# A change to a kernel

A Trainium2 kernel in raw Bass. Each change is traced through the code before it is run; then its result is given, and at the end why.

## The inputs

From the reference program:

~~~python
kernel_name = 'mk_gps_d2_gnn_r16_cf0e25'
~~~

The reference program's inputs, by name, type and shape:

~~~text
x: float32 [3125, 256]
src: int32 [100000]
dst: int32 [100000]
edge_weight: float32 [100000]
L0_gnn_eps: float32 [1]
L0_gnn_W1: float32 [256, 512]
L0_gnn_b1: float32 [512]
L0_gnn_W2: float32 [512, 256]
L0_gnn_b2: float32 [256]
L0_gnn_gamma: float32 [256]
L0_gnn_beta: float32 [256]
L0_mix_t: float32 [4]
L0_mix_w_qkv: float32 [256, 384]
L0_mix_mem_kv: float32 [2, 4, 32, 4]
L0_mix_w_out: float32 [128, 256]
L0_mix_b_out: float32 [256]
L0_mix_g_out: float32 [256]
L0_mix_g_pre: float32 [256]
L0_ffn_Wg: float32 [8, 256]
L0_ffn_bg: float32 [8]
L0_ffn_W1: float32 [8, 1024, 256]
L0_ffn_b1: float32 [8, 1024]
L0_ffn_W2: float32 [8, 256, 1024]
L0_ffn_b2: float32 [8, 256]
L1_gnn_W1: float32 [256, 256]
L1_gnn_b1: float32 [256]
L1_gnn_W2: float32 [256, 256]
L1_gnn_b2: float32 [256]
L1_mix_w_qkv: float32 [1536, 256]
L1_mix_w_out: float32 [256, 512]
L1_mix_b_out: float32 [256]
L1_ffn_Wr: float32 [256, 8]
L1_ffn_W1s: float32 [256, 1024]
L1_ffn_b1s: float32 [1024]
L1_ffn_W2s: float32 [1024, 256]
L1_ffn_b2s: float32 [256]
L1_ffn_W1p: float32 [8, 256, 1024]
L1_ffn_b1p: float32 [8, 1024]
L1_ffn_W2p: float32 [8, 1024, 256]
L1_ffn_b2p: float32 [8, 256]
~~~

## The kernel

This version passes the check below. Parts that the changes do not touch are left out, as marked.

~~~python
from contextlib import ExitStack
import concourse.bass as bass
from concourse import mybir
F32 = mybir.dt.float32
I32 = mybir.dt.int32
BF16 = mybir.dt.bfloat16
F32R = mybir.dt.float32r
U32 = mybir.dt.uint32
ALU = mybir.AluOpType
ACT = mybir.ActivationFunctionType
AX = mybir.AxisListType.X
N = 3125
D = 256
T = 25
NP = T * 128
LAST = N - (T - 1) * 128
LANES = 16
SETS = 7
STEPS = 7
ET = SETS * LANES * STEPS
BANDS = 5
BW = NP // BANDS
CW = BW // 2
BLK = NP * 128
ZEROED = (4, 8, 12, 15, 19, 22, 25)
READY = (1, 2, 4, 5, 6)
NSLOT = 32
TS = 256
HID = 1024
P1 = 2 * HID + 8
P2 = 8 * D + D
ENGINES = ("pe", "dve", "act", "pool", "sp")
def flat(waits):
    out = []
    for w in waits:
        if isinstance(w, list):
            out += flat(w)
        elif w is not None:
            out.append(w)
    return out
class Plan:
    def __init__(self, sem):
        self.sem = sem
        self.q = {e: [] for e in ENGINES}
        self.count = {}
        self.handles = {}
    def bump(self, name, by):
        if name not in self.handles:
            self.handles[name] = self.sem(name)
        self.count[name] = self.count.get(name, 0) + by
        return (name, self.count[name])
    def do(self, en, fn, *waits, inc=True):
        tok = self.bump("s_" + en, 1) if inc else None
        self.q[en].append((flat(waits), fn, "s_" + en if inc else None, 1))
        return tok
    def dma(self, en, slot, out, in_, *waits, **kw):
        tok = self.bump("d_" + slot, 16)
        self.q[en].append((flat(waits), lambda e: e.dma_start(out, in_, **kw), "d_" + slot, 16))
        return tok
    def raw_dma(self, en, slot, fn, *waits):
        tok = self.bump("d_" + slot, 16)
        self.q[en].append((flat(waits), fn, "d_" + slot, 16))
        return tok
    def code(self, en, fn, *waits):
        self.q[en].append((flat(waits), fn, None, 0))
    def emit(self, en, e):
        seen = {}
        for waits, fn, s, by in self.q[en]:
            need = {}
            for name, v in waits:
# ... lines 71 to 78 left out
class Ring:
    def __init__(self, bufs):
        self.bufs = bufs
        self.free = [[] for _ in bufs]
        self.held = [False] * len(bufs)
        self.i = -1
    def take(self):
        n = len(self.bufs)
        self.i = next(i % n for i in range(self.i + 1, self.i + 1 + n) if not self.held[i % n])
        self.held[self.i] = True
        return self.i, self.bufs[self.i], self.free[self.i]
    def give(self, i, *toks):
        self.held[i] = False
        self.free[i] = list(toks)
    def after(self, *toks):
        for f in self.free:
            f += flat(toks)
    def last(self):
        return flat(self.free)
def gps_kernel(nc, a, out):
    ctx = ExitStack()
    with ctx:
        at = {}
        def sb(name, shape, dt=F32):
            at[name] = nc.sbuf_base
            return ctx.enter_context(nc.sbuf_tensor(name, shape, dt))
        def rounded(name, n):
            return nc.alloc_sbuf_tensor_at(name + "_r", [128, n], F32R, offset=at[name])
        def dram(name, shape):
            return nc.dram_tensor(name, shape, F32, kind="Internal").ap()
        P = Plan(lambda name: ctx.enter_context(nc.semaphore(name)))
        do, dma = P.do, P.dma
        A = dram("adj", (NP * NP + LANES * 128, 2))
        AW = dram("adjw", (BANDS * T, 128, BW))
        YS = dram("ys", (NSLOT * TS, D))
        YO = dram("yo", (NSLOT * TS, D))
        X = sb("X", [128, T, D])
        XN = sb("XN", [128, T, D])
        XT = sb("XT", [128, 2, NP])
        H = sb("H", [128, 2, NP])
        WB = sb("WB", [128, 2 * (P1 + P2)])
        W1B = [WB[:, i * P1:(i + 1) * P1] for i in range(2)]
        W2B = [WB[:, 2 * P1 + i * P2:2 * P1 + (i + 1) * P2] for i in range(2)]
        ABUF = [WB[:, i * 2 * BW:(i + 1) * 2 * BW] for i in range(4)]
        CBUF = [WB[:, (8 + i) * BW:(9 + i) * BW] for i in range(3)]
        WBr, XNr = rounded("WB", 8 * BW), rounded("XN", T * D)
        SPLIT = [WBr[:, i * 2 * BW:(i + 1) * 2 * BW] for i in range(4)]
        RAW = [WB[:, (8 + i) * BW:(9 + i) * BW] for i in range(4)]
        DR = sb("DR", [128, NP])
        R1 = sb("R1", [128, 2, 8 * TS])
        SC = sb("SC", [128, 4, 512])
        CB = sb("CB", [128, 128 * 4 + 8 + 1 + 32 + 2 + LANES + 2])
# ... lines 131 to 136 left out
        wa = sb("wa", [128, 2048])
        wb_ = sb("wb_", [128, 2048])
        w1 = wa[:, 0:1024].rearrange("p (c n) -> p c n", c=2)
        w2 = wa[:, 1024:2048].rearrange("p (c n) -> p c n", c=4)
# ... lines 141 to 150 left out
        rows = sb("rows", [128, 3 * D + 8])
# ... lines 152 to 154 left out
        bankt = [ctx.enter_context(nc.psum_tensor(f"bank{i}", [128, 512], F32)) for i in range(8)]
        B = Ring([b[:, :] for b in bankt])
# ... lines 157 to 166 left out
        SW = 2 * LANES * STEPS
# ... lines 168 to 176 left out
        t_x = [dma("act", "x0", X[:, 0:T - 1, :], a["x"][0:(T - 1) * 128, :].rearrange("(t p) d -> p t d", p=128)),
               dma("act", "x1", X[0:LAST, T - 1, :], a["x"][(T - 1) * 128:N, :], tz)]
        def cload(name, dst, src):
            return dma("act", name, dst, src)
        t_g = [cload("w_w1", w1, a["g_w1"].rearrange("(c p) n -> p c n", p=128)),
# ... lines 182 to 203 left out
        zt = []
        def fill(view, src):
            zt.append(dma("sp", f"z{len(zt) % 8}", view, src, t_zero, t_diag, zt[-8] if len(zt) >= 8 else None))
        t_band = []
# ... lines 208 to 220 left out
        td = do("dve", lambda e: e.tensor_copy(dstf[:, 1:ET + 1], dsti), t_edge)
# ... lines 222 to 232 left out
        tw2 = do("dve", lambda e: e.tensor_copy(wc[:, :, 4], order.to_broadcast([128, ET])), t_cb)
        SP_ = SETS * STEPS
# ... lines 235 to 255 left out
        bi, bk, fr = B.take()
# ... lines 257 to 315 left out
        def scatter_all(e):
# ... lines 317 to 319 left out
            def wait(toks):
                for name, v in flat([toks]):
                    e.wait_ge(P.handles[name], v)
            def steps(one_at_a_time):
                if one_at_a_time:
                    wait(t_band[-1])
                for b in range(SETS):
                    if not one_at_a_time:
                        wait(t_band[ZEROED[b] - 1])
                    for s in range(STEPS):
# ... lines 330 to 332 left out
                        for l in range(LANES):
                            if s:
                                e.wait_ge(lane[l], 16 * n)
                            if one_at_a_time and (s or l):
                                e.wait_ge(lane[(l - 1) % LANES], 16 * (n + 1) if l else 16 * n)
                            c = n * LANES + l
                            e.indirect_dma_start(
# ... lines 340 to 358 left out
        rstd = small[:, 300:325]
        def rsqrt_of(dst, src, *waits, add=0.0, mul=1.0, low=None):
            if low is None:
                t = do("dve", lambda e: e.tensor_scalar(dst, src, mul, add, ALU.mult, ALU.add), *waits)
                t = do("act", lambda e: e.sqrt(dst, dst), t)
            else:
                t = do("act", lambda e: e.sqrt(dst, src), *waits)
                t = do("dve", lambda e: e.tensor_scalar(dst, dst, low, None, ALU.max), t)
            return do("dve", lambda e: e.reciprocal(dst, dst), t)
        def norm(waits, free):
            st = [do("dve", lambda e, t=t: e.bn_stats(st6[:, t, :], X[:, t, :]), waits) for t in range(T)]
            st = [do("dve", lambda e, t=t: e.bn_aggr(mv[:, t, :], st6[:, t, :]), st[t]) for t in range(T)]
            tr = rsqrt_of(rstd, mv[:, :, 1], st[-1], add=1e-5)
            return [do("dve", lambda e, t=t: e.tensor_scalar(XN[:, t, :], X[:, t, :], mv[:, t, 0:1], rstd[:, t:t + 1],
                                                             ALU.subtract, ALU.mult), tr, free) for t in range(T)]
        def turn(tn, free):
            done = []
            for c in range(2):
# ... lines 377 to 389 left out
        tt = turn(tn, [])
        qkw = 385
        qk_hi = R1[:, 1, 0:3 * qkw]
        QK = [WB[:, t * qkw:(t + 1) * qkw] if t < 22 else qk_hi[:, (t - 22) * qkw:(t - 21) * qkw] for t in range(T)]
# ... lines 394 to 399 left out
        yob = [sb(f"yo{i}", [128, 2, D]) for i in range(2)]
# ... lines 401 to 442 left out
        bi, bk, fr = B.take()
        t = do("pe", lambda e, bk=bk: e.transpose(bk[:, 0:128], km, ident), fr, t, t_cb)
        k2 = small[:, 904:906]
        ta = do("dve", lambda e, bk=bk: e.tensor_reduce(k2[:, 0:1], bk[:, 0:128], AX, ALU.max), t)
        B.give(bi, ta)
        tb = do("dve", lambda e: e.tensor_reduce(k2[:, 1:2], memk, AX, ALU.max), t_mem)
        t = do("dve", lambda e: e.tensor_tensor(k2[:, 0:1], k2[:, 0:1], k2[:, 1:2], ALU.max), ta, tb)
        t = do("dve", lambda e: e.tensor_scalar(km, ident, k2[:, 0:1], None, ALU.mult), t)
        bi, bk, fr = B.take()
# ... lines 452 to 467 left out
        bi, bk, fr = B.take()
# ... lines 469 to 478 left out
        bi, bk, fr = B.take()
# ... lines 480 to 482 left out
        bi, bk, fr = B.take()
# ... lines 484 to 489 left out
        to, tsq = [], None
        s2, r2 = small[:, 906:931], small[:, 931:956]
        for t in range(T):
# ... lines 493 to 502 left out
            B.give(bi, t1)
            tsq = do("act", lambda e, o=o, t=t: e.activation(so, o, ACT.Square, accum_out=s2[:, t:t + 1]), t1, tsq)
            to.append(t1)
        tr2 = rsqrt_of(r2, s2, tsq, low=1e-12)
        tr2 = do("dve", lambda e: e.tensor_scalar(r2, r2, 16.0, None, ALU.mult), tr2)
        tx = []
        for t in range(T):
            o = QK[t][:, 128:384] if t >= 2 else SC[:, t, 0:D]
            t1 = do("dve", lambda e, o=o, t=t: e.scalar_tensor_tensor(o, o, r2[:, t:t + 1], gout0, ALU.mult, ALU.mult), tr2)
            t2 = do("dve", lambda e, t=t: e.tensor_tensor(X[:, t, :], X[:, t, :], XN[:, t, :], ALU.add), tn[-1])
            tx.append(do("dve", lambda e, o=o, t=t: e.tensor_tensor(X[:, t, :], X[:, t, :], o, ALU.add), t1, t2))
        t_mix0 = [tx[-1], tsq]
        w1r, w2r, ablk, wblk = Ring(W1B), Ring(W2B), Ring(ABUF), Ring(CBUF)
        adj = A[0:NP * NP, :].rearrange("(b s d) k -> s b (d k)", s=NP, d=128)
        t_aw = []
        def count_pass(op, t_op, evac, after):
            outs = []
            nb = T // BANDS
            for band in range(BANDS):
                banks = [B.take() for _ in range(4)]
                for st in range(T):
                    ai, ab, afr = ablk.take()
                    tl = dma("sp", f"ab{ai}", ab.rearrange("p (b x) -> p b x", b=nb),
                             adj[st * 128:(st + 1) * 128, band * nb:(band + 1) * nb, :], afr, t_adj[band])
                    av = ab.rearrange("p (n k) -> p n k", k=2)
                    wi, wbuf, wfr = wblk.take()
                    tcp = do("act", lambda e, av=av, wbuf=wbuf: e.copy(wbuf, av[:, :, 0]), tl, wfr)
                    t_aw.append(dma("act", f"aw{wi}", AW[band * T + st], wbuf, tcp))
                    wblk.give(wi, t_aw[-1])
                    for c in range(2):
                        for j in range(2):
                            bk, fr = banks[2 * c + j][1:]
                            tm = do("pe", lambda e, bk=bk, c=c, j=j, st=st, av=av: e.matmul(
                                bk[:, 0:CW], op[:, st, c * 128:(c + 1) * 128], av[:, j * CW:(j + 1) * CW, 1],
                                start=(st == 0), stop=(st == T - 1)), fr, tl, t_op, inc=(c == 1 and j == 1))
                    ablk.give(ai, tm, tcp, degree(st, band, av, tl))
                    if st == 0 and band:
                        after(band - 1)
                for c in range(2):
                    for j in range(2):
                        bi, bk, _ = banks[2 * c + j]
                        t = evac(c, band * BW + j * CW, bk, tm)
                        B.give(bi, t)
                        outs.append(t)
            after(BANDS - 1)
            w1r.after(ablk.last(), wblk.last())
            w2r.after(ablk.last(), wblk.last())
            return outs
        split, raw = Ring(SPLIT), Ring(RAW)
        def weight_pass(hi, lo, t_op, evac):
            outs = []
            for band in range(BANDS):
                banks = [B.take() for _ in range(4)]
                for st in range(T):
                    ri, rb, rfr = raw.take()
                    tl = dma("sp", f"rw{ri}", rb, AW[band * T + st], rfr, t_aw[band * T + st])
                    si, sbuf, sfr = split.take()
                    ah, al = sbuf[:, 0:BW], sbuf[:, BW:2 * BW]
                    th_ = do("act", lambda e, ah=ah, rb=rb: e.copy(ah, rb), tl, sfr)
                    tl_ = do("dve", lambda e, ah=ah, al=al, rb=rb: e.tensor_tensor(al, rb, ah.bitcast(F32), ALU.subtract), th_)
                    raw.give(ri, tl_)
                    for c in range(2):
                        for x, y in ((hi, ah), (hi, al), (lo, ah)):
                            for j in range(2):
                                bk, fr = banks[2 * c + j][1:]
                                tm = do("pe", lambda e, bk=bk, c=c, j=j, st=st, x=x, y=y, first=(y is ah and x is hi): e.matmul(
                                    bk[:, 0:CW], x[st][:, c * 128:(c + 1) * 128], y[:, j * CW:(j + 1) * CW],
                                    start=(st == 0 and first), stop=(st == T - 1 and x is lo)),
                                    fr, th_, tl_, t_op, inc=(c == 1 and j == 1 and x is lo))
                    split.give(si, tm)
                for c in range(2):
                    for j in range(2):
                        bi, bk, _ = banks[2 * c + j]
                        free, last = evac(c, band * BW + j * CW, bk, tm)
                        B.give(bi, free)
                        outs.append(last)
            w1r.after(split.last(), raw.last())
            w2r.after(split.last(), raw.last())
            return outs
        dlast = [None] * BANDS
        def degree(st, band, av, tl):
            d = DR[:, band * BW:(band + 1) * BW]
            if st == 0:
                dlast[band] = do("dve", lambda e: e.tensor_copy(d, av[:, :, 0]), tl, t_prep)
            else:
                dlast[band] = do("dve", lambda e: e.tensor_tensor(d, d, av[:, :, 0], ALU.add), tl, dlast[band])
            return dlast[band]
        te1 = do("dve", lambda e: e.tensor_scalar(epsc, epsc, 1.0, None, ALU.add), t_eps)
        gin_done = {}
        def gin(c, n0, bk, tm):
            t = do("dve", lambda e: e.scalar_tensor_tensor(H[:, c, n0:n0 + CW], XT[:, c, n0:n0 + CW], epsc, bk[:, 0:CW],
                                                           ALU.mult, ALU.add), tm, te1, t_prep, tt)
            gin_done.setdefault(n0, []).append(t)
            return t
        hr = Ring([R1[:, i, 0:4 * CW].rearrange("p (h n) -> p h n", h=4) for i in range(2)])
        th2 = []
        def layers(band):
            for n0 in (band * BW, band * BW + CW):
                hi, hb, hfr = hr.take()
# ... lines 602 to 625 left out
        th = count_pass(XN, tn, gin, layers)
# ... lines 627 to 633 left out
        for c in range(2):
# ... lines 635 to 643 left out
            for j in range(0, NP, 640):
                tbn.append(do("dve", lambda e, c=c, j=j: e.tensor_scalar(
                    H[:, c, j:j + 640], H[:, c, j:j + 640], bsc[:, c, 0:1], bsc[:, c, 2:3], ALU.mult, ALU.add), t))
        def add_turned(src, ready, waits):
            done = []
            for t in range(0, T, 2):
# ... lines 650 to 661 left out
        tx = add_turned(H, tbn, t_mix0)
# ... lines 663 to 665 left out
        tei = sb("tei", [1, NSLOT], I32)
        rt = DR[:, :]
        def route(layer, tt, free):
            bi, bk, fr = B.take()
            for t in range(T):
# ... lines 671 to 746 left out
            for k, ok in ((0, O1), (1, O2)):
                t1 = do("dve", lambda e, ok=ok: e.tensor_tensor(ok, ok, TP, ALU.mult), t)
                t1 = do("dve", lambda e, ok=ok, k=k: e.tensor_reduce(c25[5 + k], ok, AX, ALU.add), t1)
                tpos.append(do("dve", lambda e, k=k: e.tensor_copy(pos[:, k, :], c25[5 + k]), t1, free))
            return tpos, tpr, tte
        NS = 4
        def spread(tpos, tn, waits):
            tsp = []
            for t in range(T):
                r = 128 if t < T - 1 else LAST
                for k in range(2):
                    n = 2 * t + k
                    tsp.append(P.raw_dma("pool", f"sp{n % NS}", lambda e, t=t, k=k, r=r: e.indirect_dma_start(
                        YS, bass.IndirectOffsetOnAxis(ap=pos[0:r, k, t:t + 1], axis=0), XN[0:r, t, :], None),
                        tpos, tn[t], waits, tsp[n - NS] if n >= NS else None))
            return tsp[-NS:]
        yin = Ring([SC[:, 0, :], SC[:, 1, :]])
        yT = Ring([SC[:, 2, :], SC[:, 3, :]])
        hbuf = Ring([R1[:, i, :].rearrange("p (h n) -> p h n", h=8) for i in range(2)])
        yo = Ring(yob)
        def first(w, tw, rhs, trhs, width, fun, free):
            hi, hb, hfr = hbuf.take()
            tr = []
            for hp in range(4):
                bi, bk, fr = B.take()
                for q in range(2):
                    hc = 2 * hp + q
                    for c in range(2):
                        t = do("pe", lambda e, bk=bk, q=q, c=c, hc=hc: e.matmul(
                            bk[:, q * TS:q * TS + width], w[:, c * HID + hc * 128:c * HID + (hc + 1) * 128], rhs(c),
                            start=(c == 0), stop=(c == 1)), fr, tw, trhs, inc=(q == 1 and c == 1))
                for q in range(2):
                    hc = 2 * hp + q
                    ta = do("act", lambda e, bk=bk, q=q, hc=hc, hb=hb: e.activation(
                        hb[:, hc, 0:width], bk[:, q * TS:q * TS + width], fun, bias=w[:, 2 * HID + hc:2 * HID + hc + 1]),
                        t, hfr, free)
                    tr.append(ta)
                B.give(bi, ta)
            return hi, hb, tr, t
        def second(w, tw, hi, hb, tr, width, done):
            bi, bk, fr = B.take()
            for s in range(width // 128):
                for hc in range(8):
                    t = do("pe", lambda e, bk=bk, s=s, hc=hc, hb=hb: e.matmul(
                        bk[:, s * D:(s + 1) * D], hb[:, hc, s * 128:(s + 1) * 128],
                        w[:, hc * D:(hc + 1) * D], start=(hc == 0), stop=(hc == 7)),
                        fr, tr, tw, inc=(s == width // 128 - 1 and hc == 7))
            hbuf.give(hi, t)
            td = done(bk, t, w[:, 8 * D:8 * D + D])
            B.give(bi, td)
            return t, td
        def experts(pack, fun, tte, tsp, tt, free, shared=None):
            tst, items, pend, use = [], [], None, []
            def weights(half, ring, lo, hi, i):
                wi, wb, wfr = ring.take()
                def load(e):
                    ex = 8 if i is None else bass.ds(e.value_load(tei[0:1, i:i + 1], min_val=0, max_val=7), 1)
                    src = pack[8:9, :, lo:hi] if i is None else pack[ex, :, lo:hi]
                    return e.dma_start(wb, src.rearrange("o p k -> p (o k)"))
                return wi, wb, P.raw_dma("sp", f"w{half}{wi}", load, wfr, tte if i is not None else None)
            def finish(p):
                w2i, w2b, tw2, hi, hb, tr, width, done, keep = p
                t, td = second(w2b, tw2, hi, hb, tr, width, done)
                if not keep:
                    w2r.give(w2i, td)
                use.append(td)
            if shared is not None:
                sw = weights(1, w1r, 0, P1, None), weights(2, w2r, P1, P1 + P2, None)
                for i in range(13):
                    width = TS if i < 12 else 128
                    hi, hb, tr, t = first(sw[0][1], sw[0][2], lambda c, i=i, width=width: XT[:, c, i * TS:i * TS + width],
                                          tt, width, fun, free)
                    if i == 12:
                        w1r.give(sw[0][0], t, tr)
                    if pend:
                        finish(pend)
                    pend = (*sw[1], hi, hb, tr, width, lambda bk, t, b2, i=i, width=width: shared(i, width, bk, t, b2), i < 12)
            for i in range(NSLOT):
                wi, wb, tw = weights(1, w1r, 0, P1, i)
                w2 = weights(2, w2r, P1, P1 + P2, i)
                yi, yb, yfr = yin.take()
                ty = dma("sp", f"yin{yi}", yb.rearrange("p (s d) -> p s d", s=2),
                         YS[i * TS:(i + 1) * TS, :].rearrange("(s p) d -> p s d", p=128), yfr, tsp, free)
                bi, bk, fr = B.take()
                for s in range(2):
                    for c in range(2):
                        t = do("pe", lambda e, bk=bk, yb=yb, s=s, c=c: e.transpose(
                            bk[:, c * TS + s * 128:c * TS + (s + 1) * 128],
                            yb[:, s * D + c * 128:s * D + (c + 1) * 128], ident), fr, ty, inc=(s == 1 and c == 1))
                yin.give(yi, t)
                xi, xb, xfr = yT.take()
                tx = do("dve", lambda e, bk=bk, xb=xb: e.tensor_copy(xb, bk), t, xfr, free)
                B.give(bi, tx)
                if pend:
                    finish(pend)
                hi, hb, tr, t = first(wb, tw, lambda c, xb=xb: xb[:, c * TS:(c + 1) * TS], tx, TS, fun, free)
                w1r.give(wi, t, tr)
                yT.give(xi, t)
                def done(bk, t, b2, i=i):
                    oi, ob, ofr = yo.take()
                    td = do("dve", lambda e: e.tensor_tensor(
                        ob[:, :, :], bk.rearrange("p (s d) -> p s d", s=2),
                        b2.unsqueeze(1).to_broadcast([128, 2, D]), ALU.add), t, ofr)
                    to = dma("pool", f"yo{oi}", YO[i * TS:(i + 1) * TS, :].rearrange("(s p) d -> p s d", p=128), ob[:, :, :], td)
                    yo.give(oi, to)
                    tst.append(to)
                    return td
                pend = (*w2, hi, hb, tr, TS, done, False)
            finish(pend)
            return tst[-2:], [use[-1], use[-2], w1r.last(), w2r.last(), hbuf.last(), yT.last()]
        NG = 8
        gbuf = Ring([XN[:, i, :] for i in range(NG)])
        def gather(tst, tpr, tx, waits):
            done = []
            for t in range(T):
                r = 128 if t < T - 1 else LAST
                tl = tx[t]
                for k in range(2):
                    gi, gb, gfr = gbuf.take()
                    tg = P.raw_dma("pool", f"g{gi}", lambda e, t=t, k=k, r=r, gb=gb: e.indirect_dma_start(
                        gb[0:r, :], None, YO, bass.IndirectOffsetOnAxis(ap=pos[0:r, k, t:t + 1], axis=0)), tst, gfr, waits)
                    tl = do("dve", lambda e, t=t, k=k, r=r, gb=gb: e.scalar_tensor_tensor(
                        X[0:r, t, :], gb[0:r, :], prob[0:r, k, t:t + 1], X[0:r, t, :], ALU.mult, ALU.add), tg, tl, tpr)
                    gbuf.give(gi, tl)
                done.append(tl)
            return done
        tn = norm(tx, [th, tx])
        tt = turn(tn, [th])
        tpos, tpr, tte = route(0, tt, [th2, tbn])
        tsp = spread(tpos, tn, t_zread)
# ... lines 877 to 889 left out
        dcol = small[:, 860:885]
        tdc = None
        for t in range(T):
            m = SC[:, 3, 0:128]
            tdc = do("dve", lambda e, t=t, m=m: e.tensor_tensor(m, DR[:, t * 128:(t + 1) * 128], ident, ALU.mult), tdr, tdc)
            tdc = do("dve", lambda e, t=t, m=m: e.tensor_reduce(dcol[:, t:t + 1], m, AX, ALU.add), tdc)
        w16 = small[:, 0:32].rearrange("p (c g) -> p c g", c=2)
        wkv4 = wkv.rearrange("p c (g d) -> p c g d", d=64)
        t = do("dve", lambda e: e.tensor_reduce(w16, wkv4, AX, ALU.add), t_wkv, t_prep)
        t = do("dve", lambda e: e.tensor_scalar(w16, w16, 1.0 / 64, None, ALU.mult), t)
        t_wkvc = [do("dve", lambda e, c=c: e.tensor_tensor(
            wkv4[:, c], wkv4[:, c], w16[:, c].unsqueeze(2).to_broadcast([128, 16, 64]), ALU.subtract), t) for c in range(2)]
        tst, u = experts(a["f0_pack"], ACT.Relu, tte, tsp, tt, [tpos, tpr, tte, tdc])
        split.after(u)
        raw.after(u)
        tx = gather(tst, tpr, tx, [tsp])
        tn = norm(tx, [tx])
        tt = turn(tn, [u])
        acc = B.take()
        kvb = Ring([R1[:, i // 2, (i % 2) * 1024:(i % 2) * 1024 + 1024] for i in range(4)])
        sqb = Ring([SC[:, 2 * i:2 * i + 2, :].rearrange("p a b -> p (a b)") for i in range(2)])
        dt4 = acc[1].rearrange("p (j n) -> p j n", j=4)
        afr = acc[2]
# ... lines 913 to 979 left out
        for t in range(T):
            bi, bk, fr = B.take()
            for c in range(2):
                t1 = do("pe", lambda e, bk=bk, t=t, c=c: e.matmul(
                    bk[:, 0:D], XT[:, c, t * 128:(t + 1) * 128], mw[:, c, :], start=(c == 0), stop=(c == 1)),
                    fr, tmw, inc=(c == 1))
            t1 = do("dve", lambda e, bk=bk, t=t: e.tensor_tensor(X[:, t, :], X[:, t, :], bk[:, 0:D], ALU.add), t1, tn[t])
            B.give(bi, t1)
            txa.append(do("dve", lambda e, t=t: e.tensor_tensor(X[:, t, :], X[:, t, :], bout1, ALU.add), t1))
        b9 = small[:, 964:968].rearrange("p (k c) -> p k c", k=2)
        tb9 = [do("dve", lambda e: e.tensor_scalar(b9[:, 0, :], gb1, 0.9, None, ALU.mult), t_cols),
               do("dve", lambda e: e.tensor_scalar(b9[:, 1, :], gb2, 0.9, None, ALU.mult), t_cols)]
        r1r, war, wbr = rounded("R1", 16 * D), rounded("wa", 8 * D), rounded("wb_", D)
        lows = ([r1r[:, i * D:(i + 1) * D] for i in range(16)] + [war[:, i * D:(i + 1) * D] for i in range(8)] + [wbr[:, :]])
        highs = [XNr[:, t * D:(t + 1) * D] for t in range(T)]
        def project(src, tsrc, w, free):
            done = []
            for t in range(T):
                bi, bk, fr = B.take()
                for c in range(2):
                    t1 = do("pe", lambda e, bk=bk, t=t, c=c: e.matmul(
                        bk[:, 0:D], src[:, c, t * 128:(t + 1) * 128], w[:, c, :], start=(c == 0), stop=(c == 1)),
                        fr, tsrc, t_gc, inc=(c == 1))
                t1 = do("act", lambda e, bk=bk, t=t: e.activation(highs[t], bk[:, 0:D], ACT.Copy, scale=dcol[:, t:t + 1]),
                        t1, tdc, free)
                t1 = do("dve", lambda e, bk=bk, t=t: e.scalar_tensor_tensor(
                    lows[t], bk[:, 0:D], dcol[:, t:t + 1], highs[t].bitcast(F32), ALU.mult, ALU.subtract), t1)
                B.give(bi, t1)
                done.append(t1)
            return done
        cs = Ring([SC[:, i, 0:CW] for i in range(2)])
        def conv(k, before, waits):
            def evac(c, n0, bk, tm):
                i, s, sfr = cs.take()
                t = do("dve", lambda e: e.tensor_tensor(s, bk[:, 0:CW], DR[:, n0:n0 + CW], ALU.mult), tm, sfr, waits)
                t2 = do("dve", lambda e: e.tensor_scalar(s, s, 0.9, b9[:, k, c:c + 1], ALU.mult, ALU.add), t, tb9)
                t2 = do("dve", lambda e: e.scalar_tensor_tensor(H[:, c, n0:n0 + CW], before[:, c, n0:n0 + CW], 0.1, s,
                                                               ALU.mult, ALU.add), t2, waits)
                cs.give(i, t2)
                return t, t2
            return evac
        ty = project(XT, tt, gc[0], [tt, txa])
        tc1 = weight_pass(highs, lows, ty, conv(0, XT, [tx, tt]))
        ty = project(H, tc1, gc[1], tc1)
        tc2 = weight_pass(highs, lows, ty, conv(1, H, ty))
        tx = add_turned(H, tc2, txa)
        tn = norm(tx, [tc2])
        tt = turn(tn, [tc1, txa])
        tpos, tpr, tte = route(1, tt, [tmw, txa, tst])
        tsp = spread(tpos, tn, [tst])
        def shared(i, width, bk, t, b2):
            n = width // 128
            xv = X[:, 2 * i:2 * i + n, :]
            t = do("dve", lambda e: e.tensor_tensor(
                xv, xv, bk[:, 0:n * D].rearrange("p (t d) -> p t d", d=D), ALU.add), t, tn)
            tx[2 * i:2 * i + n] = [do("dve", lambda e: e.tensor_tensor(
                xv, xv, b2.unsqueeze(1).to_broadcast([128, n, D]), ALU.add), t)] * n
            return tx[2 * i]
        tst, u = experts(a["f1_pack"], ACT.Gelu, tte, tsp, tt, [tpos, tpr, tte], shared)
        tx = gather(tst, tpr, tx, [tsp])
        tout = []
        for t in range(T):
            r = 128 if t < T - 1 else LAST
            tout.append(dma("sp", f"out{t % 8}", out[t * 128:t * 128 + r, :], X[0:r, t, :], tx[t],
                            tout[t - 8] if t >= 8 else None))
        P.code("sp", lambda e: None, tout[-8:])
        block = ctx.enter_context(nc.Block())
        @block.sync
        def _(e):
            P.emit("sp", e)
        @block.scalar
        def _(e):
            P.emit("act", e)
        @block.gpsimd
        def _(e):
            P.emit("pool", e)
        @block.vector
        def _(e):
            P.emit("dve", e)
        @block.tensor
        def _(e):
            P.emit("pe", e)
def _layout(i):
    import numpy as np
    f = {k: np.asarray(v) for k, v in i.items()}
    def tiles(v, fill):
        pad = np.full(ET * 128 - v.shape[0], fill, v.dtype)
        return np.ascontiguousarray(np.concatenate([v, pad]).reshape(ET, 128).T)
    def pcol(v):
        return v.reshape(-1, 128).T
    def pack(w1, b1, w2, b2):
        n = w1.shape[0]
        return np.concatenate([
            w1.reshape(n, 2, 128, HID).transpose(0, 2, 1, 3).reshape(n, 128, 2 * HID),
            b1.reshape(n, 8, 128).transpose(0, 2, 1),
            w2.reshape(n, 8, 128, D).transpose(0, 2, 1, 3).reshape(n, 128, 8 * D),
            np.broadcast_to(b2[:, None, :], (n, 128, D))], axis=2)
# ... lines 1077 to 1104 left out
def kernel(**inputs):
# ... lines 1106 to 1111 left out
    for name, v in _layout(inputs).items():
        v = _np.ascontiguousarray(v)
        arrays["in_" + name] = v
        args[name] = nc.dram_tensor("in_" + name, v.shape, _mybir.dt.from_np(v.dtype), kind="ExternalInput").ap()
    out = nc.dram_tensor("out_0", (N, D), _mybir.dt.float32, kind="ExternalOutput").ap()
# ... lines 1117 to 1120 left out
~~~

## The check

Each version is built for the chip and then run in the instruction-level simulator with its race detector on. The run must end, and the outputs must be finite and agree with the reference within bounds. A version can fail by a data race, a semaphore race, a deadlock, NaN or inf, wrong values, a read of memory that it has not written, or a refusal by the build. The simulator fills memory that was never written with NaN and refuses most reads of bytes that still belong to an earlier tile. The race detector takes semaphore waits and drains, with what follows from them, as order. Queue order serves between TensorE's matmuls and transposes, except in the row-tile case below; on another engine it does not order a compute instruction's write after an earlier compute instruction's read, whatever the distance. It also counts as data races, when nothing orders them, two engines on one PSUM bank and 32-partition quadrant, reads included; two matmuls from different row tiles of one tiling mode into one bank and quadrant; and two Pool instructions in which different Q7 cores both read or both write the same 16 partitions, the cores being counted from each operand's start partition. A wait on an engine's compute instruction covers its earlier compute instructions. Most reads of SBUF or PSUM bytes last written under another tensor's name are refused, padding included.

## Change 1, to the kernel above

~~~diff
--- before.py
+++ after.py
@@ -102,8 +102,8 @@
         def sb(name, shape, dt=F32):
             at[name] = nc.sbuf_base
             return ctx.enter_context(nc.sbuf_tensor(name, shape, dt))
-        def rounded(name, n):
-            return nc.alloc_sbuf_tensor_at(name + "_r", [128, n], F32R, offset=at[name])
+        def rounded(name, n, first=0):
+            return nc.alloc_sbuf_tensor_at(f"{name}_r{first}", [128, n], F32R, offset=at[name] + 4 * first)
         def dram(name, shape):
             return nc.dram_tensor(name, shape, F32, kind="Internal").ap()
         P = Plan(lambda name: ctx.enter_context(nc.semaphore(name)))
@@ -117,8 +117,6 @@
         XT = sb("XT", [128, 2, NP])
         H = sb("H", [128, 2, NP])
         WB = sb("WB", [128, 2 * (P1 + P2)])
-        W1B = [WB[:, i * P1:(i + 1) * P1] for i in range(2)]
-        W2B = [WB[:, 2 * P1 + i * P2:2 * P1 + (i + 1) * P2] for i in range(2)]
         ABUF = [WB[:, i * 2 * BW:(i + 1) * 2 * BW] for i in range(4)]
         CBUF = [WB[:, (8 + i) * BW:(9 + i) * BW] for i in range(3)]
         WBr, XNr = rounded("WB", 8 * BW), rounded("XN", T * D)
@@ -512,7 +510,7 @@
             t2 = do("dve", lambda e, t=t: e.tensor_tensor(X[:, t, :], X[:, t, :], XN[:, t, :], ALU.add), tn[-1])
             tx.append(do("dve", lambda e, o=o, t=t: e.tensor_tensor(X[:, t, :], X[:, t, :], o, ALU.add), t1, t2))
         t_mix0 = [tx[-1], tsq]
-        w1r, w2r, ablk, wblk = Ring(W1B), Ring(W2B), Ring(ABUF), Ring(CBUF)
+        ablk, wblk = Ring(ABUF), Ring(CBUF)
         adj = A[0:NP * NP, :].rearrange("(b s d) k -> s b (d k)", s=NP, d=128)
         t_aw = []
         def count_pass(op, t_op, evac, after):
@@ -536,17 +534,13 @@
                                 bk[:, 0:CW], op[:, st, c * 128:(c + 1) * 128], av[:, j * CW:(j + 1) * CW, 1],
                                 start=(st == 0), stop=(st == T - 1)), fr, tl, t_op, inc=(c == 1 and j == 1))
                     ablk.give(ai, tm, tcp, degree(st, band, av, tl))
-                    if st == 0 and band:
-                        after(band - 1)
                 for c in range(2):
                     for j in range(2):
                         bi, bk, _ = banks[2 * c + j]
                         t = evac(c, band * BW + j * CW, bk, tm)
                         B.give(bi, t)
                         outs.append(t)
-            after(BANDS - 1)
-            w1r.after(ablk.last(), wblk.last())
-            w2r.after(ablk.last(), wblk.last())
+                after(band)
             return outs
         split, raw = Ring(SPLIT), Ring(RAW)
         def weight_pass(hi, lo, t_op, evac):
@@ -576,8 +570,6 @@
                         free, last = evac(c, band * BW + j * CW, bk, tm)
                         B.give(bi, free)
                         outs.append(last)
-            w1r.after(split.last(), raw.last())
-            w2r.after(split.last(), raw.last())
             return outs
         dlast = [None] * BANDS
         def degree(st, band, av, tl):
@@ -760,100 +752,170 @@
                         YS, bass.IndirectOffsetOnAxis(ap=pos[0:r, k, t:t + 1], axis=0), XN[0:r, t, :], None),
                         tpos, tn[t], waits, tsp[n - NS] if n >= NS else None))
             return tsp[-NS:]
-        yin = Ring([SC[:, 0, :], SC[:, 1, :]])
-        yT = Ring([SC[:, 2, :], SC[:, 3, :]])
-        hbuf = Ring([R1[:, i, :].rearrange("p (h n) -> p h n", h=8) for i in range(2)])
-        yo = Ring(yob)
-        def first(w, tw, rhs, trhs, width, fun, free):
-            hi, hb, hfr = hbuf.take()
-            tr = []
-            for hp in range(4):
+        PC = 2 * HID
+        wbr2, hr_, xtr, drr = rounded("WB", 2 * PC, P1 + P2), rounded("H", 3 * PC), rounded("XT", 2 * PC), rounded("DR", PC)
+        r1r, war, scr = rounded("R1", 2 * PC), rounded("wa", PC), rounded("SC", 4 * TS)
+        raw1, raw2 = WB[:, 0:P1], WB[:, P1:P1 + P2]
+        b1s = [WB[:, P1 + P2 + 2 * PC + 8 * i:P1 + P2 + 2 * PC + 8 * i + 8] for i in range(2)]
+        b2s = [rows[:, i * D:(i + 1) * D] for i in range(2)]
+        def piece(t, i):
+            return t[:, i * PC:(i + 1) * PC]
+        yob_ = Ring(yob)
+        def experts(layer, pack, fun, tte, tsp, tt, free, shared=None):
+            xt = XT[:, :, :].rearrange("p c n -> p (c n)")
+            e0, e1, e2 = ((piece(xtr, 0), piece(xtr, 1), xt[:, 2 * PC:3 * PC]) if layer == 0 else
+                          (drr[:, :], war[:, :], wb_[:, :]))
+            w1s = Ring([(piece(wbr2, 0), piece(wbr2, 1), b1s[0]), (piece(XNr, 0), piece(XNr, 1), b1s[1])])
+            w2s = Ring([(piece(r1r, 0), piece(r1r, 1), b2s[0]), (piece(hr_, 0), piece(XNr, 2), b2s[1])])
+            hid = Ring([(piece(hr_, 1), piece(hr_, 2)), (e0, e1)])
+            stage = Ring([e2[:, i * 512:(i + 1) * 512] for i in range(4)])
+            xs = Ring([(scr[:, 0:2 * TS], scr[:, 2 * TS:4 * TS])])
+            yin = Ring([SC[:, 2, :], SC[:, 3, :]])
+            raw = Ring([raw1]), Ring([raw2])
+            for r in (w1s, w2s, hid, stage, xs, yin, *raw):
+                r.after(free)
+            w1s.free[1] += flat([tsp])
+            w2s.free[1] += flat([tsp])
+            tst = []
+            def load(half, i):
+                lo, hi = ((0, P1), (P1, P1 + P2))[half]
+                wi, wb, wfr = raw[half].take()
+                def start(e):
+                    ex = slice(8, 9) if i is None else bass.ds(e.value_load(tei[0:1, i:i + 1], min_val=0, max_val=7), 1)
+                    return e.dma_start(wb, pack[ex, :, lo:hi].rearrange("o p k -> p (o k)"))
+                return wi, wb, P.raw_dma("sp", f"w{half}", start, wfr, tte if i is not None else None)
+            def parts(half, loaded):
+                ring = (w1s, w2s)[half]
+                ri, rb, tl = loaded
+                wi, (h, l, b), wfr = ring.take()
+                th_ = do("act", lambda e: e.copy(h, rb[:, 0:PC]), tl, wfr)
+                en = "dve" if half == 0 else "pool"
+                tb = do(en, lambda e: e.tensor_copy(b, rb[:, PC:]), tl, wfr)
+                tl_ = do(en, lambda e: e.tensor_tensor(l, rb[:, 0:PC], h.bitcast(F32), ALU.subtract), th_)
+                raw[half].give(ri, tl_, tb)
+                return wi, h, l, b, [th_, tl_, tb]
+            def first(w, x, width):
+                _, wh, wl, b, tw = w
+                xh, xl, tx = x
+                hi, (hh, hl), hfr = hid.take()
+                tr = []
+                for hp in range(4):
+                    bi, bk, fr = B.take()
+                    for q in range(2):
+                        hc = 2 * hp + q
+                        for c in range(2):
+                            for n, (u, v) in enumerate(((wh, xh), (wh, xl), (wl, xh))):
+                                t = do("pe", lambda e, bk=bk, q=q, c=c, hc=hc, u=u, v=v, n=n: e.matmul(
+                                    bk[:, q * TS:q * TS + width], u[:, c * HID + hc * 128:c * HID + (hc + 1) * 128],
+                                    v[:, c * width:(c + 1) * width], start=(c == 0 and n == 0), stop=(c == 1 and n == 2)),
+                                    fr, tw, tx, inc=(q == 1 and c == 1 and n == 2))
+                    si, sb_, sfr = stage.take()
+                    for q in range(2):
+                        hc = 2 * hp + q
+                        ta = do("act", lambda e, bk=bk, q=q, hc=hc, sb_=sb_: e.activation(
+                            sb_[:, q * width:(q + 1) * width], bk[:, q * TS:q * TS + width], fun, bias=b[:, hc:hc + 1]),
+                            t, sfr)
+                    B.give(bi, ta)
+                    o = slice(2 * hp * width, 2 * (hp + 1) * width)
+                    t1 = do("dve", lambda e, sb_=sb_, o=o: e.tensor_copy(hh[:, o], sb_[:, 0:2 * width]), ta, hfr)
+                    t1 = do("dve", lambda e, sb_=sb_, o=o: e.tensor_tensor(
+                        hl[:, o], sb_[:, 0:2 * width], hh[:, o].bitcast(F32), ALU.subtract), t1)
+                    stage.give(si, t1)
+                    tr.append(t1)
+                return hi, hh, hl, tr, t, ta
+            def second(w, h, width, done, last):
+                wi, wh, wl, b, tw = w
+                hi, hh, hl, tr = h[0:4]
                 bi, bk, fr = B.take()
-                for q in range(2):
-                    hc = 2 * hp + q
-                    for c in range(2):
-                        t = do("pe", lambda e, bk=bk, q=q, c=c, hc=hc: e.matmul(
-                            bk[:, q * TS:q * TS + width], w[:, c * HID + hc * 128:c * HID + (hc + 1) * 128], rhs(c),
-                            start=(c == 0), stop=(c == 1)), fr, tw, trhs, inc=(q == 1 and c == 1))
-                for q in range(2):
-                    hc = 2 * hp + q
-                    ta = do("act", lambda e, bk=bk, q=q, hc=hc, hb=hb: e.activation(
-                        hb[:, hc, 0:width], bk[:, q * TS:q * TS + width], fun, bias=w[:, 2 * HID + hc:2 * HID + hc + 1]),
-                        t, hfr, free)
-                    tr.append(ta)
-                B.give(bi, ta)
-            return hi, hb, tr, t
-        def second(w, tw, hi, hb, tr, width, done):
-            bi, bk, fr = B.take()
-            for s in range(width // 128):
-                for hc in range(8):
-                    t = do("pe", lambda e, bk=bk, s=s, hc=hc, hb=hb: e.matmul(
-                        bk[:, s * D:(s + 1) * D], hb[:, hc, s * 128:(s + 1) * 128],
-                        w[:, hc * D:(hc + 1) * D], start=(hc == 0), stop=(hc == 7)),
-                        fr, tr, tw, inc=(s == width // 128 - 1 and hc == 7))
-            hbuf.give(hi, t)
-            td = done(bk, t, w[:, 8 * D:8 * D + D])
-            B.give(bi, td)
-            return t, td
-        def experts(pack, fun, tte, tsp, tt, free, shared=None):
-            tst, items, pend, use = [], [], None, []
-            def weights(half, ring, lo, hi, i):
-                wi, wb, wfr = ring.take()
-                def load(e):
-                    ex = 8 if i is None else bass.ds(e.value_load(tei[0:1, i:i + 1], min_val=0, max_val=7), 1)
-                    src = pack[8:9, :, lo:hi] if i is None else pack[ex, :, lo:hi]
-                    return e.dma_start(wb, src.rearrange("o p k -> p (o k)"))
-                return wi, wb, P.raw_dma("sp", f"w{half}{wi}", load, wfr, tte if i is not None else None)
-            def finish(p):
-                w2i, w2b, tw2, hi, hb, tr, width, done, keep = p
-                t, td = second(w2b, tw2, hi, hb, tr, width, done)
-                if not keep:
-                    w2r.give(w2i, td)
-                use.append(td)
-            if shared is not None:
-                sw = weights(1, w1r, 0, P1, None), weights(2, w2r, P1, P1 + P2, None)
-                for i in range(13):
-                    width = TS if i < 12 else 128
-                    hi, hb, tr, t = first(sw[0][1], sw[0][2], lambda c, i=i, width=width: XT[:, c, i * TS:i * TS + width],
-                                          tt, width, fun, free)
-                    if i == 12:
-                        w1r.give(sw[0][0], t, tr)
-                    if pend:
-                        finish(pend)
-                    pend = (*sw[1], hi, hb, tr, width, lambda bk, t, b2, i=i, width=width: shared(i, width, bk, t, b2), i < 12)
-            for i in range(NSLOT):
-                wi, wb, tw = weights(1, w1r, 0, P1, i)
-                w2 = weights(2, w2r, P1, P1 + P2, i)
+                for s in range(width // 128):
+                    for hc in range(8):
+                        for n, (u, v) in enumerate(((hh, wh), (hh, wl), (hl, wh))):
+                            t = do("pe", lambda e, s=s, hc=hc, u=u, v=v, n=n: e.matmul(
+                                bk[:, s * D:(s + 1) * D], u[:, hc * width + s * 128:hc * width + (s + 1) * 128],
+                                v[:, hc * D:(hc + 1) * D], start=(hc == 0 and n == 0), stop=(hc == 7 and n == 2)),
+                                fr, tr, tw, inc=(s == width // 128 - 1 and hc == 7 and n == 2))
+                hid.give(hi, t)
+                td = done(bk, t, b)
+                B.give(bi, td)
+                if last:
+                    w2s.give(wi, td)
+            def halves(src, ready, width):
+                xi, (xh, xl), xfr = xs.take()
+                t1 = do("dve", lambda e: e.tensor_copy(xh[:, 0:2 * width], src), ready, xfr)
+                t2 = do("dve", lambda e: e.tensor_tensor(xl[:, 0:2 * width], src, xh[:, 0:2 * width].bitcast(F32), ALU.subtract), t1)
+                return xi, xh, xl, t2
+            def tokens(i):
                 yi, yb, yfr = yin.take()
-                ty = dma("sp", f"yin{yi}", yb.rearrange("p (s d) -> p s d", s=2),
-                         YS[i * TS:(i + 1) * TS, :].rearrange("(s p) d -> p s d", p=128), yfr, tsp, free)
+                return yi, yb, dma("sp", f"yin{yi}", yb.rearrange("p (s d) -> p s d", s=2),
+                                   YS[i * TS:(i + 1) * TS, :].rearrange("(s p) d -> p s d", p=128), yfr, tsp)
+            def turned(y):
+                yi, yb, ty = y
                 bi, bk, fr = B.take()
                 for s in range(2):
                     for c in range(2):
-                        t = do("pe", lambda e, bk=bk, yb=yb, s=s, c=c: e.transpose(
+                        t = do("pe", lambda e, s=s, c=c: e.transpose(
                             bk[:, c * TS + s * 128:c * TS + (s + 1) * 128],
                             yb[:, s * D + c * 128:s * D + (c + 1) * 128], ident), fr, ty, inc=(s == 1 and c == 1))
                 yin.give(yi, t)
-                xi, xb, xfr = yT.take()
-                tx = do("dve", lambda e, bk=bk, xb=xb: e.tensor_copy(xb, bk), t, xfr, free)
-                B.give(bi, tx)
-                if pend:
-                    finish(pend)
-                hi, hb, tr, t = first(wb, tw, lambda c, xb=xb: xb[:, c * TS:(c + 1) * TS], tx, TS, fun, free)
-                w1r.give(wi, t, tr)
-                yT.give(xi, t)
-                def done(bk, t, b2, i=i):
-                    oi, ob, ofr = yo.take()
+                x = halves(bk, t, TS)
+                B.give(bi, x[3])
+                return x
+            def done(i):
+                def put(bk, t, b2):
+                    oi, ob, ofr = yob_.take()
                     td = do("dve", lambda e: e.tensor_tensor(
                         ob[:, :, :], bk.rearrange("p (s d) -> p s d", s=2),
                         b2.unsqueeze(1).to_broadcast([128, 2, D]), ALU.add), t, ofr)
                     to = dma("pool", f"yo{oi}", YO[i * TS:(i + 1) * TS, :].rearrange("(s p) d -> p s d", p=128), ob[:, :, :], td)
-                    yo.give(oi, to)
+                    yob_.give(oi, to)
                     tst.append(to)
                     return td
-                pend = (*w2, hi, hb, tr, TS, done, False)
-            finish(pend)
-            return tst[-2:], [use[-1], use[-2], w1r.last(), w2r.last(), hbuf.last(), yT.last()]
+                return put
+            pend = None
+            if shared is not None:
+                s1 = parts(0, load(0, None))
+                s2 = parts(1, load(1, None))
+            l1, l2 = load(0, 0), load(1, 0)
+            w1 = [parts(0, l1)]
+            l1 = load(0, 1)
+            y = tokens(0)
+            if shared is not None:
+                for i in range(13):
+                    width = TS if i < 12 else 128
+                    x = halves(XT[:, :, i * TS:i * TS + width], tt, width)
+                    h = first(s1, x[1:], width)
+                    xs.give(x[0], h[4])
+                    if pend:
+                        second(*pend)
+                    pend = (s2, h, width, lambda bk, t, b2, i=i, width=width: shared(i, width, bk, t, b2), i == 12)
+                w1s.give(s1[0], h[4], h[5])
+            w2 = parts(1, l2)
+            l2 = load(1, 1)
+            w1.append(parts(0, l1))
+            l1 = load(0, 2)
+            x = turned(y)
+            y = tokens(1)
+            for i in range(NSLOT):
+                w = w1.pop(0)
+                h = first(w, x[1:], TS)
+                w1s.give(w[0], h[4], h[5])
+                xs.give(x[0], h[4])
+                if i + 1 < NSLOT:
+                    x = turned(y)
+                if i + 2 < NSLOT:
+                    y = tokens(i + 2)
+                    w1.append(parts(0, l1))
+                if i + 3 < NSLOT:
+                    l1 = load(0, i + 3)
+                if pend:
+                    second(*pend)
+                pend = (w2, h, TS, done(i), True)
+                if i + 1 < NSLOT:
+                    w2 = parts(1, l2)
+                if i + 2 < NSLOT:
+                    l2 = load(1, i + 2)
+            second(*pend)
+            return tst[-2:], [r.last() for r in (w1s, w2s, hid, stage, xs, yin, *raw)]
         NG = 8
         gbuf = Ring([XN[:, i, :] for i in range(NG)])
         def gather(tst, tpr, tx, waits):
@@ -899,7 +961,7 @@
         t = do("dve", lambda e: e.tensor_scalar(w16, w16, 1.0 / 64, None, ALU.mult), t)
         t_wkvc = [do("dve", lambda e, c=c: e.tensor_tensor(
             wkv4[:, c], wkv4[:, c], w16[:, c].unsqueeze(2).to_broadcast([128, 16, 64]), ALU.subtract), t) for c in range(2)]
-        tst, u = experts(a["f0_pack"], ACT.Relu, tte, tsp, tt, [tpos, tpr, tte, tdc])
+        tst, u = experts(0, a["f0_pack"], ACT.Relu, tte, tsp, tt, [tpos, tpr, tte, tdc, tx, th, ablk.last(), wblk.last()])
         split.after(u)
         raw.after(u)
         tx = gather(tst, tpr, tx, [tsp])
@@ -989,7 +1051,7 @@
         b9 = small[:, 964:968].rearrange("p (k c) -> p k c", k=2)
         tb9 = [do("dve", lambda e: e.tensor_scalar(b9[:, 0, :], gb1, 0.9, None, ALU.mult), t_cols),
                do("dve", lambda e: e.tensor_scalar(b9[:, 1, :], gb2, 0.9, None, ALU.mult), t_cols)]
-        r1r, war, wbr = rounded("R1", 16 * D), rounded("wa", 8 * D), rounded("wb_", D)
+        wbr = rounded("wb_", D)
         lows = ([r1r[:, i * D:(i + 1) * D] for i in range(16)] + [war[:, i * D:(i + 1) * D] for i in range(8)] + [wbr[:, :]])
         highs = [XNr[:, t * D:(t + 1) * D] for t in range(T)]
         def project(src, tsrc, w, free):
@@ -1035,7 +1097,7 @@
             tx[2 * i:2 * i + n] = [do("dve", lambda e: e.tensor_tensor(
                 xv, xv, b2.unsqueeze(1).to_broadcast([128, n, D]), ALU.add), t)] * n
             return tx[2 * i]
-        tst, u = experts(a["f1_pack"], ACT.Gelu, tte, tsp, tt, [tpos, tpr, tte], shared)
+        tst, u = experts(1, a["f1_pack"], ACT.Gelu, tte, tsp, tt, [tpos, tpr, tte, tx, tc2, split.last(), raw.last()], shared)
         tx = gather(tst, tpr, tx, [tsp])
         tout = []
         for t in range(T):
~~~

### Trace

1. Hunks in order.
 - `rounded` gains `first`: the name becomes `{name}_r{first}`, the offset gains 4 bytes per column.
 - `W1B`/`W2B` go, and with them rings `w1r`/`w2r` and their four `after` calls.
 - `count_pass`: `after(band)` now runs after the band's four banks are given back.
 - New aliases over WB, H, XT, DR, R1, wa and SC; b1 goes into WB, b2 into `rows`.
 - `experts` is rewritten: FP32R high/low pairs; rings `w1s`, `w2s`, `hid`, `stage`, `xs`, `yin` and two raw rings; semaphores `d_w0`, `d_w1`; new Pool compute.
 - Both `experts` calls get a layer number and longer `free` lists. `r1r` and `war` are now made earlier.

2. Bounds in columns. PC=2048, P1=2056, P2=2304.
 - WB has 2*4360=8720. raw1 is 0:2056, raw2 2056:4360, `wbr2` 4360:8456, `b1s` 8456:8464 and 8464:8472. These are disjoint and inside.
 - `hr_` takes 6144 of H's 6400; `xtr` 4096 of XT's 6400, with e2 at 4096:6144. R1 has 2*2048=4096, exactly 2*PC. DR 2048 of 3200, wa 2048 of 2048, SC 1024 of 2048.
 - XNr is 6400, so `piece(XNr, 2)` ends at 6144. No SBUF is added. The names WB_r0, WB_r4360, XN_r0, H_r0 and so on are distinct.

3. `count_pass`: does `layers(band)` find its inputs? `gin_done[n0]` receives c=0 and c=1 from `evac`, both before `after(band)`. All four `B.give(bi, t)` precede it, so eight banks are free. The omitted body of `layers` asks only for earlier tokens. The change narrows overlap, not order.

4. Ring holds, layer 0. `load(0,0)` and `load(1,0)` hold the raw slots. `parts(0,l1)` takes w1s[0] and frees raw[0], then `load(0,1)`. Next `parts(1,l2)` takes w2s[0], `load(1,1)`; `parts(0,l1)` takes w1s[1], `load(0,2)`. `turned` takes the only xs slot.
 - i=0: `first` uses w1s[0] and hid[0]; both w1s[0] and xs are given before `turned(y)` takes xs again. Weight 2 takes w1s[0]. w2 of expert 1 takes w2s[1].
 - i=1: `first` takes hid[1] while hid[0] is pending; `second` gives hid[0] and w2s[0]; w2 of expert 2 takes w2s[0].
 - i=30: token block 31 is turned, no w1 is appended, and w2 of expert 31 is prepared. i=31: `first`, `second` of 30, then the final `second`. Every `next` finds a slot.

5. Layer 1. s1 takes w1s[0], s2 w2s[0], expert 0's w1 takes w1s[1]. Thirteen shared trips alternate hid; i=12 is pending in hid[0] with w2s[0]. Expert 0's w2 takes w2s[1], and expert 1's w1 takes w1s[0] after `w1s.give(s1[0], h[4], h[5])`. The i=0 trip takes hid[1]; its `second` carries `last` = `i == 12` = True and gives w2s[0]. Every wait names a token created earlier, so the plan order itself is a valid execution order.

6. Single-slot raw buffer: can the next DMA overwrite bytes ScalarE still reads? The slot is given with `tl_, tb`, and `tl_` waits on `th_`, which is the ScalarE read. `d_w0` also rises only after its previous value was waited on through `tl`. No semaphore race.

7. The `l` write waits only on `th_`. PE's old reads of that slot are in `wfr`, which `th_` waits on; the order follows transitively. `b` waits on `wfr` directly; for w1 that has ScalarE's last bias read h[5], for w2 the `td` that reads b2.

8. `hid` and `stage`: `hh` waits `ta, hfr`; `hl` waits on `hh`; `stage.give(si, t1)` follows both reads. Indexing: hp writes columns 2*hp*width onward, so hc sits at hc*width, which `second` reads. With width 128, columns 0:1024 are used and the `s` loop has one trip.

9. PSUM groups. In `first`, q=0 runs all six matmuls before q=1 starts, on disjoint columns; the start flag clears bits and not data, as the Trainium skill's PSUM page states. Order is (hi,hi),(hi,lo),(lo,hi), start on the first, stop on the sixth. `second` has 24 per s. ScalarE waits for q=1's final matmul, so no two engines share the bank. `turned` gives the bank only after `x[3]`, the second DVE read.

10. XN reuse. Slot 1 of w1s and w2s waits on `tsp`; the four last tokens chain back through `tsp[n - NS]`, covering every spread read. PE's read in `turn` precedes `tpos` through `route` (body partly omitted). Afterwards `gather` writes XN 0:2048 with waits `tst`, `gfr`, `tsp`: the last yo DMA waits on `td`, which waits on the last `second` matmul, and that is later in PE's in-order queue than every read of w1s[1].

11. XT and H. Layer 0 overwrites XT, which `turn(tn, [u])` rewrites whole under its own name before layer 1 uses it. H is last read by `add_turned`, covered by `tx` in `free`; `conv` rewrites H before `project(H, ...)`. Layer 1 keeps XT for the shared expert and puts e0, e1, e2 in DR, wa, wb_. DR's last conv read is in `tc2`, wa and wb_ as `lows` are covered by `split.last()`. Each pair is written and read under the same alias, `bitcast(F32)` included.

12. SC: `tdc` covers SC[:,3]; `tc2` covers the `cs` slots. `sqb` and `kvb` come in lines partly left out; their waits cannot be read.

13. `rows[:, 0:512]` receives b2 in layer 0, while `bout1` is read after it. If `bout1` lay in these columns the result would be wrong. The lines defining it are left out; 2D:3D remains untouched, and nothing printed shows an overlap.

14. Pool operands: w2's copy and subtract touch only SBUF, legal for GpSimd. All start at partition 0, so each core stays on its own partitions; `th_` comes from ScalarE by semaphore. FP32R output from Pool is new; no printed rule forbids it.

15. Shapes: in layer 1 `halves` gets `XT[:, :, i*TS:...]`, shape [128,2,256], against `xh[:, 0:512]`. The element counts agree (512, and 256 for width 128) and the traversal c*width+n matches what `first` reads. Whether the builder insists on equal shapes is not shown; other lines rearrange first, as in `bk.rearrange("p (s d) -> p s d", s=2)`. This stays a risk of refusal, not a finding.

16. Weighing: no race, stuck ring or stale read follows from the printed lines. The riskiest new access is the weight pair in XN, closed by `w1s.free[1] += flat([tsp])` before it and by the `tst` wait in `gather` after it. Remaining doubts are the mixed shapes in `halves` (refusal) and the hidden layout of `rows` (wrong values). The forecast is a pass.

Verdict before the run: it passes the check (chance of passing: 71 in 100).

### Result

The version passed the check.

## Why change 1 passed

A near version failed with a data race:

~~~text
RaceCondition: Single-core race (core 0)
WRITE(WB_r4360_51) without proper synchronization with prior op READ(WB) that updates d_aw0 to 672, but this WRITE only waited on d_aw0 >= 656. The prior op is SDMA packets on HWDGE queue of Activation (qActDynamicHW) engines 0,1,2,3,4,5,6,7,8,9,10,11,12,13,14,15 (#146 on engine 0).
Prior Instruction I-4772 : ACT DMACopy wait:S[s_act]>=311 out=[dt.float32@adjw_set+10076160:[[640, 128], [1, 640]]] in=[dt.float32@WB_set+5120:[[8720, 128], [1, 640]]] queue=qActDynamicHW mode=Copy oob_is_err=True cce_op=AluOpType.bypass single_packet=False ant_dge_precooked=True  update:S[d_aw0]+=16
[cut]
~~~

From that version to this one:

~~~diff
--- before.py
+++ after.py
@@ -962,5 +962,5 @@
         t_wkvc = [do("dve", lambda e, c=c: e.tensor_tensor(
             wkv4[:, c], wkv4[:, c], w16[:, c].unsqueeze(2).to_broadcast([128, 16, 64]), ALU.subtract), t) for c in range(2)]
-        tst, u = experts(0, a["f0_pack"], ACT.Relu, tte, tsp, tt, [tpos, tpr, tte, tdc, tx, th])
+        tst, u = experts(0, a["f0_pack"], ACT.Relu, tte, tsp, tt, [tpos, tpr, tte, tdc, tx, th, ablk.last(), wblk.last()])
         split.after(u)
         raw.after(u)
@@ -1098,5 +1098,5 @@
                 xv, xv, b2.unsqueeze(1).to_broadcast([128, n, D]), ALU.add), t)] * n
             return tx[2 * i]
-        tst, u = experts(1, a["f1_pack"], ACT.Gelu, tte, tsp, tt, [tpos, tpr, tte, tx, tc2], shared)
+        tst, u = experts(1, a["f1_pack"], ACT.Gelu, tte, tsp, tt, [tpos, tpr, tte, tx, tc2, split.last(), raw.last()], shared)
         tx = gather(tst, tpr, tx, [tsp])
         tout = []
~~~

The easiest place to break is WB between the count pass and the first `experts` call. `CBUF` occupies WB columns 5120:7040, and `AW` DMAs still read it. The new `wbr2` pieces cover 4360:8456, so they overlap all three `CBUF` slots.

The removed `w1r.after(ablk.last(), wblk.last())` and its `w2r` twin used to carry those reads. Now `free` does, applied by `r.after(free)`; `parts` then passes it as `wfr` to the ScalarE copy into `h`. The passing call puts `ablk.last(), wblk.last()` in that list.

The near version lacked both. Its message names a DMA reading `WB_set+5120`, 640 columns, which is `CBUF[0]`, and a write to `WB_r4360_51`. The 125 stages over three slots give slot 0 42 DMAs, and 42*16=672. The write had only `d_aw0 >= 656`, the 41st, which the ring's own reuse of the slot supplies (likely through the last `wfr`). `th` and `tx` hold compute tokens and name no `aw` DMA in the printed lines.

The rule comes from the message: a compute write needs a wait that covers the read of an earlier DMA on the `act` or `sp` queue. The DMA page agrees that only the full completion count shows a DMA has finished.

For layer 1, `split.last(), raw.last()` look redundant: `tc2` waits on `tm`, which waits on `th_` and `tl_`. Dropping them alone was not run.

On a chip. No chip run of this version is shown, and a pass in the simulator leaves that open.

The trace in hindsight. The forecast was right, but the deciding risk was never traced. Step 1 noted the "longer `free` lists", and step 2 checked that the new WB pieces were disjoint from each other, not from `CBUF` and `ABUF`. No later step asked who still reads WB when layer 0 starts. Step 16 chose the weight pair in XN as riskiest, while the near run broke in WB.



Steps 4 to 9 do close the rings, the single raw slots and the PSUM groups. The result settles step 15's doubt about shapes in `halves`, step 14's about FP32R output from Pool, and step 13's about `rows`, as far as the check sees. Steps 10, 11, 12 and 13 leaned on left-out lines of `route`, `turn`, `add_turned`, the SC rings and `bout1`.

To carry over. When buffers are re-carved and ring `after` calls are removed, list every earlier user of the overlapped columns, outgoing DMA reads included, and find the new wait that carries each one's final completion.
